# Paged sliding-window attention with rotary positions, per-sequence mixing and adapters

A Trainium2 kernel in raw Bass, and a series of changes to it. Each change is traced through the code, then its result is given.

The kernel treats 128 sequences of 32 rows as 32 tiles of four, and first mixes rows, projects, normalises and rotates each tile, scattering new key and value rows to a DRAM scratch. It then walks 64 couples of sequences: window blocks are gathered for eight sequences at a time into one of two halves of `kvbuf`, from the cache and from patched blocks. The tensor engine transposes the keys through `psK`, the scalar engine copies them into `kT`, and the values pass through `d_val` into `vnat`. In the middle of the run, each period computes scores, a softmax with its maximum, the value products, and, by turns, the projection or the adapter and final matmuls of an earlier tile. Every engine runs its own instruction stream, and counting semaphores such as `s["unit"]`, `s["unite"]`, `s["pv"]` and `s["y"]` order them.

## The inputs

The reference program's inputs, by name, type and shape:

~~~text
x: float32 [128, 32, 256]
itok_B_0_7: int32 [128]
itok_B_1_198: int32 [128]
itok_Bx257_0_4111: int32 [128, 257]
itok_B_37_3939: int32 [128]
itok_B_0_6: int32 [128]
L0_cond_weights: float32 [8, 32, 32]
L1_cond_weights: float32 [200, 32, 32]
L2_cond_Wq: float32 [256, 256]
L2_cond_Wk: float32 [128, 256]
L2_cond_Wv: float32 [128, 256]
L2_cond_Wo: float32 [256, 256]
L2_cond_q_norm_scale: float32 [32]
L2_cond_k_norm_scale: float32 [32]
L2_cond_k_blocks: float32 [4112, 4, 16, 32]
L2_cond_v_blocks: float32 [4112, 4, 16, 32]
L3_cond_W: float32 [256, 256]
L3_cond_A: float32 [8, 16, 256]
L3_cond_Bm: float32 [8, 256, 16]
L3_cond_scalings: float32 [8]
~~~

## The kernel

This version passes the check below. Parts that the changes do not touch are left out, as marked.

~~~python
from contextlib import ExitStack
import numpy as np
import concourse.bass as bass
from concourse import mybir
ALU = mybir.AluOpType
ACT = mybir.ActivationFunctionType
F32 = mybir.dt.float32
BF16 = mybir.dt.bfloat16
I32 = mybir.dt.int32
AX_X = mybir.AxisListType.X
P = 128
SEQS = 128
ROWS = 32
FEAT = 256
TILES = 32
PAIRS = TILES // 2
SPT = 4
HEADS, KVH, HD = 8, 4, 32
BLOCK = 16
BLKW = KVH * BLOCK * HD
NBLOCKS = 16 * 257
SLOTS = 257
WINDOW = 128
WB = 11
WS = 12
SPG = 8
GROUPS = SEQS // SPG
GR = SPG * WS
KEYS = WB * BLOCK
HALF = KEYS // 2
ENT = 3 * SEQS
FIRST_ENT = WINDOW // BLOCK
SKIP = 65536
ADAPTERS, RANK = 8, 16
UNITS = 4
COUPLES = SEQS // 2
CPG = SPG // 2
KV = 2 * KVH * HD
W_PARTS = (1024, 512, 512, 256, 256)
NEG = -1.0e30
EPS = 1e-6
MAGIC = 12582912.0
TWO_PI = 6.283185307179586
# ... lines 44 to 46 left out
class Chain:
    def __init__(self, engine, sem):
        self.engine, self.sem, self.base, self.n = engine, sem, 0, 0
    def mark(self, instruction):
        instruction.then_inc(self.sem, 1)
        self.n += 1
    def wait(self):
        self.engine.wait_ge(self.sem, self.base + self.n)
    def link(self, instruction):
        self.mark(instruction)
        self.wait()
    def start(self, base):
        self.base, self.n = base, 0
def spread(ap, axis, n):
    ap = ap.unsqueeze(axis)
    shape = list(ap.shape)
    shape[axis] = n
    return ap.broadcast_to(shape)
def drop(ap):
    return ap.rearrange("p o n -> p (o n)")
def wait_from(engine, sem, value):
    if isinstance(value, int) and value <= 0:
        return
    engine.wait_ge(sem, value)
def build(nc, x, subj, cond, table, lens, adapt, w0, w1, weights, qns, kns, kv, lsc, out):
    with ExitStack() as ctx:
        ctx.enter_context(nc.allow_non_contiguous_dma(reason="index columns and adapter factors"))
        def sb(name, shape, dt=F32):
            return ctx.enter_context(nc.sbuf_tensor(name, shape, dt))
        def sem(name):
            return ctx.enter_context(nc.semaphore(name))
        def dram(name, shape, dt=F32):
            return nc.dram_tensor(name, shape, dt).ap()
# ... lines 80 to 111 left out
        def tmp(n, dt=F32):
            a = q1[:, used[0]:used[0] + n]
            used[0] += n
            return a if dt == F32 else a.bitcast(dt)
# ... lines 116 to 190 left out
        psS = ctx.enter_context(nc.psum_tensor("score_banks", [P, KVH, 512], F32))
        psP = [ctx.enter_context(nc.psum_tensor(f"probT_bank{i}", [P, 512], F32)) for i in range(2)]
        psK = ctx.enter_context(nc.psum_tensor("keys_bank", [P, 512], F32))
        psZ = ctx.enter_context(nc.psum_tensor("out_bank", [P, 512], F32))
# ... lines 195 to 212 left out
        N_IDX = 11
        X_FIRST = 8
# ... lines 215 to 218 left out
        def col(v):
            return v.rearrange("(b o) -> b o", o=1)
        def bcast(v, n):
            return v.partition_broadcast(n)
        block = ctx.enter_context(nc.Block())
        @block.sync
        def _(sp):
# ... lines 226 to 266 left out
            def store(m, par):
                sp.wait_ge(s["y"], m + 1)
                sp.dma_start(out.rearrange("(t b) c f -> t (b c) f", b=SPT)[bass.ds(m, 1)].rearrange("t p f -> p (t f)"),
                             ys[:, par, :]).then_inc(s_out[par], 16)
            def values_out(grp, par):
                sp.wait_ge(s_raw[par], (grp - par) * 8 + 16)
                sp.wait_ge(s_patched[par], (grp - par) * 8 + 16)
                sp.dma_start(d_val[par].rearrange("(r t) n -> r t n", t=BLOCK),
                             kvbuf[0:GR, par, :].rearrange("p (t k n) -> p k t n", t=BLOCK, k=2)[:, 1]
                             ).then_inc(s_v_out[par], 16)
            def values_in(grp, par, first):
                sp.wait_ge(s_v_out[par], (grp - par) * 8 + 16)
                if not first:
                    sp.wait_ge(s["pv"], grp * CPG - CPG)
                keys = d_val[par].rearrange("(b k) n -> k b n", b=SPG)
                for h in range(2):
                    sp.dma_start(vnat[:, par, :, h, :], keys[HALF * h:HALF * h + HALF]).then_inc(s_v_in[par], 16)
            def step(grp, par):
                values_out(grp, par)
                if not (isinstance(grp, int) and grp == 2):
                    store(grp * 2 - 5, 1)
                store(grp * 2 - 4, 0)
                values_in(grp, par, False)
# ... lines 290 to 295 left out
            step(3, 1)
            with sp.Fori(2, GROUPS // 2) as two:
                step(two * 2, 0)
                step(two * 2 + 1, 1)
            for m in range(TILES - 5, TILES):
                store(m, m % 2)
# ... lines 302 to 304 left out
        def _(pool):
            ch = Chain(pool, s["pool_chain"])
            g = nc.gpsimd
            kw = dict(allow_small_or_imprecise_dtypes=True)
            g.iota(rel, pattern=[[1, SLOTS]], base=0, channel_multiplier=0, **kw)
            g.iota(e_plus, pattern=[[1, ENT]], base=1, channel_multiplier=0, **kw)
            g.iota(own[:], pattern=[[1, 3]], base=1, channel_multiplier=3, **kw)
            g.iota(pidx[:, 0:1], pattern=[[0, 1]], base=0, channel_multiplier=1)
            g.iota(kmt[:], pattern=[[-1, ROWS]], base=0, channel_multiplier=1, **kw)
            g.iota(iota8[:], pattern=[[1, ADAPTERS]], base=0, channel_multiplier=0, **kw)
            g.iota(iotat[:], pattern=[[1, ROWS]], base=0, channel_multiplier=0, **kw)
            g.memset(v_upper.rearrange("p (b s) -> p b s", s=3)[:, :, 1:2], 99.0)
            g.memset(v_upper.rearrange("p (b s) -> p b s", s=3)[:, :, 2:3], 0.0)
# ... lines 318 to 323 left out
            ch.mark(g.memset(bdmask[:], 1.0))
            ch.link(g.memset(maskB[:], 0.0))
            ch.mark(g.affine_select(out=ident[:], in_=ident[:], compare_op=ALU.not_equal, fill=1.0, base=0,
                                    pattern=[[-1, P]], channel_multiplier=1))
            ch.mark(g.affine_select(out=bdmask[:], in_=bdmask[:], compare_op=ALU.is_ge, fill=0.0, base=0,
                                    pattern=[[-ROWS, SPT], [0, ROWS]], channel_multiplier=1))
            ch.link(g.affine_select(out=maskB[0:64], in_=maskB[0:64], compare_op=ALU.is_ge, fill=NEG, base=-1,
                                    pattern=[[BLOCK, WB], [1, BLOCK]], channel_multiplier=-1))
            ch.mark(g.affine_select(out=maskB[0:64], in_=maskB[0:64], compare_op=ALU.is_ge, fill=NEG, base=WINDOW,
                                    pattern=[[-BLOCK, WB], [-1, BLOCK]], channel_multiplier=1))
            ch.link(g.affine_select(out=bdmask[:], in_=bdmask[:], compare_op=ALU.is_ge, fill=0.0, base=ROWS - 1,
                                    pattern=[[ROWS, SPT], [0, ROWS]], channel_multiplier=-1))
            gates_set = g.memset(gates[:], 0.0)
            gates_set.then_inc(s["consts"], 1)
            pool.wait_ge(s["consts"], 1)
            ch.mark(g.iota(negk[64:96, :], pattern=[[0, 1]], base=0, channel_multiplier=-1, **kw))
            ch.link(g.affine_select(out=maskB[64:96], in_=maskB[64:96], compare_op=ALU.not_equal, fill=NEG, base=0,
                                    pattern=[[1, WB], [0, BLOCK]], channel_multiplier=-1))
            g.memset(gates[:], 0.0).then_inc(s["masks"], 1)
            pool.wait_ge(s["ld_mix"], 32)
            for l, w in ((0, w0), (1, w1)):
                g.indirect_dma_start(mix_raw[:, l, :], None, w.rearrange("n c d -> n (c d)"),
                                     bass.IndirectOffsetOnAxis(ap=mixi[:, l:l + 1], axis=0),
                                     bounds_check=w.shape[0] - 1, oob_is_err=False).then_inc(s["mix_gather"], 16)
            def entry_gather(e):
                g.indirect_dma_start(region[:, (e + 1) % 2, :], None, kvflat,
                                     bass.IndirectOffsetOnAxis(ap=enti[:, e:e + 1], axis=0),
                                     bounds_check=NBLOCKS - 1, oob_is_err=False).then_inc(s_blk_in[(e + 1) % 2], 16)
            def gate():
                ch.wait()
                ch.mark(g.tensor_tensor(gates[0:1, 0:1], gates[0:1, 1:2], gates[0:1, 2:3], ALU.add))
            def mix_weights(n, j):
                wait_from(pool, s["l1"], n - 1)
                g.tensor_tensor(wbd[:, j].rearrange("p l (b d) -> p l b d", b=SPT),
                                spread(mixw[:, :, bass.ds(n, 1), :].rearrange("p l o d -> p l (o d)"), 2, SPT),
                                spread(bdmask[:], 1, 2), ALU.mult).then_inc(s["wbd"], 1)
            def swap(n, j):
                pool.wait_ge(s["norm"], n + 1)
                wait_from(pool,  s["roped"], n - 1)
                src = qn[:, j, :].rearrange("p (h u d) -> p h u d", u=2, d=16)
                dst = rs[:, j, :].rearrange("p (h u d) -> p h u d", u=2, d=16)
                for a, b, w in ((0, 8, 1), (8, 12, 3)):
                    ins = g.tensor_tensor(dst[:, a:b], src[:, a:b, ::-1, :],
                                          spread(drop(rope[:, bass.ds(n, 1), w, :]).rearrange("p (u d) -> p u d", u=2), 1, b - a),
                                          ALU.mult)
                ins.then_inc(s["swap"], 1)
            def scatter(n, j, first):
                if not first:
                    pool.wait_ge(s_scat[j], (n - j) * 8)
                ch.link(g.tensor_copy(rowcol[:, j:j + 1], rowidx[:, bass.ds(n, 1)]))
                pool.wait_ge(s["roped"], n + 1)
                pool.wait_ge(s["vrow"], n + 1)
                gate()
                g.indirect_dma_start(d_new, bass.IndirectOffsetOnAxis(ap=rowcol[:, j:j + 1], axis=0),
                                     stage[:, j, 256:512], None, bounds_check=ENT * BLOCK - 1, oob_is_err=False
                                     ).then_inc(s_scat[j], 16)
            def part2(i, first, weights):
                for j in range(2):
                    swap(i * 2 + j, j)
                if weights:
                    for j in range(2):
                        mix_weights(i * 2 + 6 + j, j)
                if first:
                    pool.wait_ge(s["row_in"], 16)
                    pool.wait_ge(s_blk_st[0], 16)
                    pool.wait_ge(s_blk_st[1], 32)
                for j in range(2):
                    scatter(i * 2 + j, j, first)
            def tile_in(m, par, first):
                if not first:
                    pool.wait_ge(s["scores"], m * 2 - 2)
                ch.mark(g.tensor_copy(mask4[:, par].rearrange("p q (s u t) -> p (q s) u t", s=2, u=2),
                                      spread(maskA[:, bass.ds(m * SPT, SPT), :], 2, 2)))
                ch.mark(g.tensor_copy(qs[:, par, :], qtres[:, bass.ds(m, 1), :].rearrange("p o n -> p (o n)")))
                ch.wait()
                g.tensor_tensor(gates[0:1, 0:1], gates[0:1, 1:2], gates[0:1, 2:3], ALU.add).then_inc(s["tile_in"], 1)
            def columns(grp, par):
                ch.link(g.tensor_copy(wincol[:, par, :], winidx[:, :, bass.ds(grp, 1)].rearrange("p k o -> p (k o)")))
                gate()
            def from_cache(grp, par):
                g.indirect_dma_start(kvbuf[0:GR, par, :], None, kvflat,
                                     bass.IndirectOffsetOnAxis(ap=wincol[:, par, 0:1], axis=0),
                                     bounds_check=NBLOCKS - 1, oob_is_err=False).then_inc(s_raw[par], 16)
            def from_patched(grp, par):
                pool.wait_ge(s_raw[par], (grp - par) * 8 + 16)
                gate()
                g.indirect_dma_start(kvbuf[0:GR, par, :], None, d_patched,
                                     bass.IndirectOffsetOnAxis(ap=wincol[:, par, 1:2], axis=0),
                                     bounds_check=ENT - 1, oob_is_err=False).then_inc(s_patched[par], 16)
            def fetch(grp, par):
                pool.wait_ge(s["unit"], grp * UNITS - UNITS)
                pool.wait_ge(s_v_out[par], (grp - par) * 8)
                columns(grp, par)
                from_cache(grp, par)
                from_patched(grp, par)
            ch.link(g.memset(kvbuf[0:GR].rearrange("p a n -> p (a n)"), 0.0))
            pool.wait_ge(s["mix_load"], 32)
            for j in range(2):
                mix_weights(j, j)
            pool.wait_ge(s["ent_idx"], 1)
            entry_gather(0)
            pool.wait_ge(s["trig"], 2)
            pool.wait_ge(s["mix_store"], 16)
            entry_gather(1)
            for n in range(2, 4):
                mix_weights(n, n % 2)
            pool.wait_ge(s_blk_st[1], 16)
            entry_gather(2)
            for n in range(4, 6):
                mix_weights(n, n % 2)
            part2(0, True, True)
            pool.wait_ge(s["win_in"], 32)
            for grp in range(2):
                columns(grp, grp)
                from_cache(grp, grp)
            part2(1, False, True)
            base = ch.base + ch.n
            with pool.Fori(2, PAIRS - 3) as i:
                ch.start(base + (i - 2) * 4)
                part2(i, False, True)
                assert ch.n == 4
            ch.start(base + 4 * (PAIRS - 5))
            part2(PAIRS - 3, False, False)
            part2(PAIRS - 2, False, False)
            part2(PAIRS - 1, False, False)
            for j in range(2):
                pool.wait_ge(s_scat[j], 16 * TILES // 2)
            gate()
            for grp in range(2):
                from_patched(grp, grp)
            pool.wait_ge(s["roped"], TILES)
            pool.wait_ge(s["qte"], TILES)
            pool.wait_ge(s["maskA"], 2)
            for m in range(2):
                tile_in(m, m, True)
            fetch(2, 0)
            def part3(grp, par):
                tile_in(grp * 2 - 4, 0, False)
                tile_in(grp * 2 - 3, 1, False)
                fetch(grp, par)
            base = ch.base + ch.n
            with pool.Fori(0, GROUPS // 2 - 2) as two:
                ch.start(base + two * 14)
                part3(two * 2 + 3, 1)
                part3(two * 2 + 4, 0)
                assert ch.n == 14, ch.n
            ch.start(base + 14 * (GROUPS // 2 - 2))
            part3(GROUPS - 1, 1)
            for m in range(TILES - 4, TILES):
                tile_in(m, m % 2, False)
        @block.scalar
        def _(act):
            a = nc.scalar
            act.wait_ge(s["angles"], 1)
            a.activation(sinb, ang, ACT.Sin)
            a.activation(cosb, kq, ACT.Sin, bias=halfpi[:], scale=-1.0).then_inc(s["trig"], 1)
            def xT_out(n, j):
                act.wait_ge(s["xt"], n + 1)
                wait_from(act, s["qkv"], n - 1)
                a.copy(x2T[:, j].rearrange("p c n -> p (c n)"), psT[j][:, 0:256]).then_inc(s["xte"], 1)
            def keep_x(n, j):
                act.wait_ge(s["xte"], n + 1)
                a.copy(xres[:, bass.ds(n, 1), :].rearrange("p t f -> p (t f)"),
                       x2T[:, j].rearrange("p c n -> p (c n)")).then_inc(s["xcopy"], 1)
            def squares(n, j):
                act.wait_ge(s["qkv"], n + 1)
                wait_from(act, s["sumsq"], n - 1)
                a.activation(sq[:, j, :], psQKV[j][:, 0:384], ACT.Square).then_inc(s["square"], 1)
            def values(n, j):
                wait_from(act, s["vrow"], n - 1)
                a.copy(vnew[:, j, :], psQKV[j][:, 384:512]).then_inc(s["vcopy"], 1)
            def value_rows(n, j, i):
                act.wait_ge(s["vcopy"], n + 1)
                wait_from(act, s_scat[j], i * 16)
                a.copy(stage[:, j, 384:512], vnew[:, j, :]).then_inc(s["vrow"], 1)
            def root(n, j):
                act.wait_ge(s["sumsq"], n + 1)
                wait_from(act, s["norm"], n - 1)
                a.activation(sd[:, j, :], ss[:, j, :], ACT.Sqrt, bias=epsb[:], scale=1.0 / HD).then_inc(s["root"], 1)
            def qT_out(n, j):
                act.wait_ge(s["qt"], n + 1)
                a.copy(qtres[:, bass.ds(n, 1), :].rearrange("p o (b u t) -> p u (o b) t", u=2, b=SPT),
                       psQT[j][:, 0:256].rearrange("p (u b t) -> p u b t", u=2, b=SPT)).then_inc(s["qte"], 1)
            def part2(i, s1, s2, s3, s4):
# ... lines 508 to 510 left out
                if s2:
                    squares(i * 2 + 2, 0)
                    values(i * 2 + 2, 0)
                if s4:
                    for j in range(2):
                        qT_out(i * 2 - 2 + j, j)
                if s2:
                    root(i * 2 + 2, 0)
                    squares(i * 2 + 3, 1)
                    values(i * 2 + 3, 1)
                if s1:
                    for j in range(2):
# ... lines 523 to 536 left out
            def unit_out(grp, par, u):
                act.wait_ge(s["unit"], grp * UNITS + (u + 1))
                if not (isinstance(grp, int) and grp < 2):
                    act.wait_ge(s["scores"], grp * CPG - CPG)
                a.copy(kT[:, par, :, 4 * u:4 * u + 4].rearrange("p r o -> p o r"),
                       psK[:, 0:4 * GR].rearrange("p (o r) -> p o r", o=4)).then_inc(s["unite"], 1)
            def exps(c, par, half):
                act.wait_ge(s["negmax"], c * 2 + (half + 1))
                if half == 0 and not (isinstance(c, int) and c < 2):
                    act.wait_ge(s["pt"], c * 2 - 2)
                for h in (2 * half, 2 * half + 1):
                    ins = a.activation(prob[:, par, h, :], psS[:, h, 0:KEYS], ACT.Exp, bias=negm[:, par, h:h + 1],
                                       accum_out=sums[:, par, h:h + 1])
                if half:
                    ins.then_inc(s["expd"], 1)
            def probT_out(c, par):
                act.wait_ge(s["pt"], c * 2 + 1)
                if not (isinstance(c, int) and c < 2):
                    act.wait_ge(s["pv"], c - 1)
                a.copy(probT[:, par, 0, :], psP[0][0:HALF, :]).then_inc(s["pte0"], 1)
            def heads_out(c, par, m):
                act.wait_ge(s["ot"], c + 1)
                if par == 0:
                    wait_from(act, s["wo"], m)
                a.copy(oT[:, :, 64 * par:64 * par + 64].rearrange("p u (s t) -> p u s t", s=2),
                       turned_heads.rearrange("p (s u t) -> p u s t", s=2, u=2)).then_inc(s["ote"], 1)
            def y_out(m, par):
                act.wait_ge(s["l3"], m + 1)
                if not (isinstance(m, int) and m < 2):
                    act.wait_ge(s_out[par], (m - par) * 8)
                a.copy(ys[:, par, :], psZ[:, 0:256]).then_inc(s["y"], 1)
            def period(o, k):
                known = isinstance(o, int)
                c, m, par = o * 8 + k, o * 4 + k // 2, k % 2
                first, last = known and c == 0, known and c == COUPLES - 1
                if par == 0 and not (known and m < 2):
                    y_out(m - 2, (k // 2) % 2)
                if not last:
                    exps(c + 1, 1 - par, 0)
                if not first:
                    heads_out(c - 1, 1 - par, m)
                probT_out(c, par)
                if not last:
                    exps(c + 1, 1 - par, 1)
                ahead = (k + 1) // CPG + 1
                if not (known and o * 2 + ahead >= GROUPS):
                    unit_out(o * 2 + ahead, ahead % 2, (k + 1) % CPG)
            act.wait_ge(s_blk_st[0], 16)
            act.wait_ge(s_blk_st[1], 32)
            for u in range(UNITS):
                unit_out(0, 0, u)
            for half in range(2):
                exps(0, 0, half)
            unit_out(1, 1, 0)
            for k in range(8):
                period(0, k)
            with act.Fori(1, COUPLES // 8 - 1) as o:
                for k in range(8):
                    period(o, k)
            for k in range(8):
                period(COUPLES // 8 - 1, k)
            y_out(TILES - 2, 0)
            heads_out(COUPLES - 1, 1, TILES - 1)
            y_out(TILES - 1, 1)
        @block.vector
        def _(dve):
            v = nc.vector
            ch = Chain(dve, s["dve_chain"])
            link = ch.link
            dve.wait_ge(s["consts"], 1)
            dve.wait_ge(s["ld_idx"], 16 * N_IDX)
# ... lines 608 to 621 left out
            ch.mark(v.memset(win_i[:], SKIP))
            link(v.tensor_tensor(idf[:, 1:2], idf[:, 3:4], idf[:, 0:1], ALU.subtract))
            link(v.tensor_scalar(idf[:, 2:3], idf[:, 1:2], 1.0 / BLOCK, -float(FIRST_ENT), ALU.mult, ALU.add))
            link(v.tensor_scalar(rel, rel, idf[:, 2:3], None, ALU.subtract))
# ... lines 626 to 659 left out
            def add1(n, j):
                dve.wait_ge(s["l0"], n + 1)
                wait_from(dve, s["l1"], n - 1)
                v.tensor_tensor(x1s[:, j, :], xres[:, bass.ds(n, 1), :].rearrange("p o f -> p (o f)"),
                                psMix[j][:, 0:256], ALU.add).then_inc(s["x1"], 1)
            def add2(n, j):
                dve.wait_ge(s["l1"], n + 1)
                wait_from(dve, s["xt"], n - 1)
                v.tensor_tensor(x2s[:, j, :], x1s[:, j, :], psMix[j][:, 0:256], ALU.add).then_inc(s["x2"], 1)
            def sumsq(n, j):
                dve.wait_ge(s["square"], n + 1)
                wait_from(dve, s["root"], n - 1)
                v.tensor_reduce(ss[:, j, :], sq[:, j, :].rearrange("p (h d) -> p h d", d=HD), axis=AX_X,
                                op=ALU.add).then_inc(s["sumsq"], 1)
            def norm(n, j):
                dve.wait_ge(s["root"], n + 1)
                ch.link(v.reciprocal(ri[:, j, :], sd[:, j, :]))
                wait_from(dve, s["swap"], n - 1)
                v.tensor_tensor(qn[:, j, :].rearrange("p (h d) -> p h d", d=HD),
                                psQKV[j][:, 0:384].rearrange("p (h d) -> p h d", d=HD),
                                spread(ri[:, j, :], 2, HD), ALU.mult
                                ).then_inc(s["norm"], 1)
            def rotate(n, j):
                dve.wait_ge(s["norm"], n + 1)
                for a_, b_, w in ((0, 8, 0), (8, 12, 2)):
                    ch.mark(v.tensor_tensor(rc[:, j, 32 * a_:32 * b_].rearrange("p (h d) -> p h d", d=HD),
                                            qn[:, j, 32 * a_:32 * b_].rearrange("p (h d) -> p h d", d=HD),
                                            spread(drop(rope[:, bass.ds(n, 1), w, :]), 1, b_ - a_), ALU.mult))
            def finish(n, j, i):
                ch.wait()
                dve.wait_ge(s["swap"], n + 1)
                wait_from(dve, s["qt"], n - 1)
                wait_from(dve, s_scat[j], i * 16)
                v.tensor_tensor(stage[:, j, 0:384], rc[:, j, :], rs[:, j, :], ALU.add).then_inc(s["roped"], 1)
# ... lines 694 to 751 left out
            T = lambda k: tok[:, k, :]
# ... lines 753 to 774 left out
            v.scalar_tensor_tensor(out=rows_i[:], in0=T(3), scalar=-float(SKIP), in1=T(5), op0=ALU.mult,
                                   op1=ALU.add).then_inc(s["row_idx"], 1)
            link(v.tensor_scalar(junk[:, 0:WB], entf[:, 0:WB], 0.0, None, ALU.is_gt))
            link(v.tensor_scalar(junk[:, 16:16 + WB], entf[:, 0:WB], float(SKIP - 1), None, ALU.add))
            v.scalar_tensor_tensor(out=win_i[:, 0, 0:WB], in0=junk[:, 0:WB], scalar=float(SKIP), in1=blkw[:, 0:WB],
                                   op0=ALU.mult, op1=ALU.add).then_inc(s["win_idx"], 1)
# ... lines 781 to 783 left out
            part2(1, True, True, True)
            base = ch.base + ch.n
            with dve.Fori(2, PAIRS - 2) as i:
                ch.start(base + (i - 2) * 6)
                part2(i, True, True, True)
                assert ch.n == 6
            ch.start(base + 6 * (PAIRS - 4))
            part2(PAIRS - 2, False, True, True)
            part2(PAIRS - 1, False, False, True)
            def maxes(c, par, half):
                dve.wait_ge(s["scores"], c + 1)
                v.tensor_reduce(negm[:, par, 2 * half:2 * half + 2], psS[:, 2 * half:2 * half + 2, 0:KEYS],
                                axis=AX_X, op=ALU.max, negate=True).then_inc(s["negmax"], 1)
            def inverse(c, par):
                dve.wait_ge(s["expd"], c + 1)
                v.reciprocal(rinv[:, par, :], sums[:, par, :]).then_inc(s["rinv"], 1)
            def normalise(c, par):
                dve.wait_ge(s["pv"], c + 1)
                dve.wait_ge(s["rinv"], c + 1)
                v.tensor_tensor(osb[:, par, :].rearrange("p (g d) -> p g d", g=KVH),
                                heads.rearrange("p (g d) -> p g d", g=KVH), spread(rinv[:, par, :], 2, HD), ALU.mult
                                ).then_inc(s["normed"], 1)
            def probT_out(c, par):
                dve.wait_ge(s["pt"], c * 2 + 2)
                v.tensor_copy(probT[:, par, 1, :], psP[1][0:HALF, :]).then_inc(s["pte1"], 1)
            def add3(m):
                dve.wait_ge(s["wo"], m + 1)
                v.tensor_tensor(x3T, xres[:, bass.ds(m, 1), :].rearrange("p o f -> p (o f)"), psZ[:, 0:256],
                                ALU.add).then_inc(s["x3"], 1)
            def adapt_in(m):
                dve.wait_ge(s["xa"], m + 1)
                v.tensor_tensor(xam.rearrange("p (b t) -> p b t", b=SPT),
                                psZ[:, 256:256 + P].rearrange("p (b t) -> p b t", b=SPT),
                                spread(admask[:, bass.ds(m * SPT, SPT)], 2, ROWS),
                                ALU.mult).then_inc(s["xam"], 1)
            def period(o, k):
                known = isinstance(o, int)
                c, m, par = o * 8 + k, o * 4 + k // 2, k % 2
                first, last = known and c == 0, known and c == COUPLES - 1
                if not last:
                    maxes(c + 1, 1 - par, 0)
                if not first:
                    normalise(c - 1, 1 - par)
                if par == 1 and not (known and m < 1):
                    adapt_in(m - 1)
                if not last:
                    maxes(c + 1, 1 - par, 1)
                inverse(c, par)
                probT_out(c, par)
                if par == 0 and not (known and m < 1):
                    add3(m - 1)
            dve.wait_ge(s["qte"], TILES)
# ... lines 836 to 839 left out
            for k in range(8):
                period(0, k)
            with dve.Fori(1, COUPLES // 8 - 1) as o:
                for k in range(8):
                    period(o, k)
            for k in range(8):
                period(COUPLES // 8 - 1, k)
            normalise(COUPLES - 1, 1)
            add3(TILES - 1)
            adapt_in(TILES - 1)
        @block.tensor
        def _(pe):
# ... lines 852 to 854 left out
            def mix0(n, j):
                pe.wait_ge(s["wbd"], n + 1)
                wait_from(pe, s["x2"], n - 1)
                t_.matmul(psMix[j][:, 0:256], wbd[:, j, 0, :],
                          xres[:, bass.ds(n, 1), :].rearrange("p o f -> p (o f)"), start=True, stop=True).then_inc(s["l0"], 1)
            def mix1(n, j):
                pe.wait_ge(s["x1"], n + 1)
                t_.matmul(psMix[j][:, 0:256], wbd[:, j, 1, :], x1s[:, j, :], start=True, stop=True
                          ).then_inc(s["l1"], 1)
            def xT(n, j):
                pe.wait_ge(s["x2"], n + 1)
                wait_from(pe, s["xte"], n - 1)
                for c in range(2):
                    ins = t_.transpose(psT[j][:, P * c:P * c + P], x2s[:, j, P * c:P * c + P], ident[:])
                ins.then_inc(s["xt"], 1)
            def qkv(n, j):
                pe.wait_ge(s["xte"], n + 1)
                wait_from(pe, s["norm"], n - 1)
                wait_from(pe, s["vcopy"], n - 1)
                for c in range(2):
                    ins = t_.matmul(psQKV[j][:, :], x2T[:, j, c, :], wqkvT[:, c, :], start=(c == 0), stop=(c == 1))
                ins.then_inc(s["qkv"], 1)
            def qT(n, j):
                pe.wait_ge(s["roped"], n + 1)
                wait_from(pe, s["qte"], n - 1)
                for u in range(2):
                    ins = t_.transpose(psQT[j][:, P * u:P * u + P], stage[:, j, P * u:P * u + P], ident[:])
                ins.then_inc(s["qt"], 1)
# ... lines 883 to 891 left out
                if s1:
                    for j in range(2):
                        mix1(i * 2 + 4 + j, j)
                if s2:
                    qkv(i * 2 + 3, 1)
                if s1:
                    for j in range(2):
                        xT(i * 2 + 4 + j, j)
            pe.wait_ge(s["ld_x"], 16)
            part2(-2, True, False, False)
            part2(-1, True, True, False)
            part2(0, True, True, False)
            part2(1, True, True, True)
            with pe.Fori(2, PAIRS - 2) as i:
                pe.wait_ge(s["ld_x_rest"], i * 16 - 16)
                part2(i, True, True, True)
            part2(PAIRS - 2, False, True, True)
            part2(PAIRS - 1, False, False, True)
            part2(PAIRS, False, False, True)
            pe.wait_ge(s["qte"], TILES)
            pe.wait_ge(s["norm"], TILES)
            pe.wait_ge(s["vcopy"], TILES)
            pe.wait_ge(s["w3_plus_one"], 1)
            def unit(grp, par, u):
                if not (isinstance(grp, int) and grp == 0):
                    pe.wait_ge(s["unite"], grp * UNITS + (u if isinstance(u, int) else u))
                elif u > 0:
                    pe.wait_ge(s["unite"], u)
                if u == 0:
                    pe.wait_ge(s_raw[par], (grp - par) * 8 + 16)
                    pe.wait_ge(s_patched[par], (grp - par) * 8 + 16)
                for o in range(4):
                    ins = t_.transpose(psK[:, o * GR:(o + 1) * GR],
                                       kvbuf[0:GR, par, KV * (4 * u + o):KV * (4 * u + o) + P], ident[0:GR, 0:GR])
                ins.then_inc(s["unit"], 1)
            def scores(c, k, grp, m):
                wait_from(pe, s["expd"], c)
                if k % 2 == 0:
                    pe.wait_ge(s["tile_in"], m + 1)
                if k % CPG == 0:
                    pe.wait_ge(s["unite"], grp * UNITS + UNITS)
                par, tile = (k // CPG) % 2, (k // 2) % 2
                for g_ in range(KVH):
                    t_.matmul(psS[:, g_, 0:KEYS], mask4[:, tile, k % 2, :], maskB[:].rearrange("p o i -> p (o i)"),
                              start=True, stop=True, skip_group_check=True)
                for b in range(2):
                    for g_ in range(KVH):
                        ins = t_.matmul(psS[64 * b:64 * b + 64, g_, 0:KEYS],
                                        qs[HD * g_:HD * g_ + HD, tile, P * (k % 2) + 64 * b:P * (k % 2) + 64 * b + 64],
                                        kT[HD * g_:HD * g_ + HD, par, WS * (2 * (k % CPG) + b):WS * (2 * (k % CPG) + b) + WB, :],
                                        start=False, stop=True, skip_group_check=True)
                ins.then_inc(s["scores"], 1)
            def probs_T(c, par):
                pe.wait_ge(s["expd"], c + 1)
                for h, done in enumerate((s["pte0"], s["pte1"])):
                    wait_from(pe, done, c)
                    for g_ in range(KVH):
                        ins = t_.transpose(psP[h][0:HALF, P * g_:P * g_ + P], prob[:, par, g_, HALF * h:HALF * h + HALF], ident[:])
                    ins.then_inc(s["pt"], 1)
            def values(c, k, grp, units):
                pe.wait_ge(s["pte0"], c + 1)
                pe.wait_ge(s["pte1"], c + 1)
                if k % CPG == 0:
                    pe.wait_ge(s_v_in[(k // CPG) % 2], (grp - (k // CPG) % 2) * 16 + 32)
                pe.wait_ge(s["unite"], units)
                for g_ in range(KVH):
                    for h in range(2):
                        for b in range(2):
                            ins = t_.matmul(heads[64 * b:64 * b + 64, HD * g_:HD * g_ + HD],
                                            probT[:, k % 2, h, P * g_ + 64 * b:P * g_ + 64 * b + 64],
                                            vnat[:, (k // CPG) % 2, 2 * (k % CPG) + b, h, HD * g_:HD * g_ + HD],
                                            start=(h == 0), stop=(h == 1), skip_group_check=True)
                ins.then_inc(s["pv"], 1)
            def heads_T(c, par, m):
                pe.wait_ge(s["normed"], c + 1)
                if par == 0:
                    wait_from(pe, s["xam"], m)
                else:
                    wait_from(pe, s["y"], m - 1)
                t_.transpose(turned_heads, osb[:, par, :], ident[:]).then_inc(s["ot"], 1)
            def project(m):
                pe.wait_ge(s["ote"], m * 2 + 2)
                for f in range(2):
                    for u in range(2):
                        ins = t_.matmul(psZ[:, P * f:P * f + P], woT[:, u, P * f:P * f + P], oT[:, u, :],
                                        start=(u == 0), stop=(u == 1))
                ins.then_inc(s["wo"], 1)
            def adapter(m):
                pe.wait_ge(s["x3"], m + 1)
                for f in range(2):
                    ins = t_.matmul(psZ[:, 256:256 + P], laT[:, f, :], x3T[:, P * f:P * f + P], start=(f == 0), stop=(f == 1))
                ins.then_inc(s["xa"], 1)
            def final(m, heads_before):
                pe.wait_ge(s["xam"], m + 1)
                pe.wait_ge(s["ote"], heads_before)
                for f in range(2):
                    t_.matmul(psZ[:, 0:256], x3T[:, P * f:P * f + P], w3T[:, f, :], start=(f == 0), stop=False)
                t_.matmul(psZ[:, 0:256], xam, lbT, start=False, stop=True).then_inc(s["l3"], 1)
            def period(o, k):
                known = isinstance(o, int)
                c, m, par = o * 8 + k, o * 4 + k // 2, k % 2
                first, last = known and c == 0, known and c == COUPLES - 1
                ahead = (k + 1) // CPG + 1
                units = not (known and o * 2 + ahead >= GROUPS)
                done = c + 5 if units else GROUPS * UNITS
                if not last:
                    scores(c + 1, (k + 1) % 8, o * 2 + (k + 1) // CPG, o * 4 + (k + 1) // 2)
                if not first:
                    values(c - 1, (k - 1) % 8, o * 2 + (0 if k else -1) + (k - 1) // CPG * (k > 0), done)
                if par == 1 and not (known and m < 1):
                    adapter(m - 1)
                probs_T(c, par)
                if not first:
                    heads_T(c - 1, 1 - par, m)
                if units:
                    if not first:
                        pe.wait_ge(s["normed"], c)
                    unit(o * 2 + ahead, ahead % 2, (k + 1) % CPG)
                if not (known and m < 1):
                    if par == 0:
                        project(m - 1)
                    else:
                        final(m - 1, c)
            for u in range(UNITS):
                unit(0, 0, u)
            scores(0, 0, 0, 0)
            unit(1, 1, 0)
            for k in range(8):
                period(0, k)
            with pe.Fori(1, COUPLES // 8 - 1) as o:
                for k in range(8):
                    period(o, k)
            for k in range(8):
                period(COUPLES // 8 - 1, k)
            values(COUPLES - 1, 7, GROUPS - 1, GROUPS * UNITS)
            heads_T(COUPLES - 1, 1, TILES)
            project(TILES - 1)
            adapter(TILES - 1)
            final(TILES - 1, COUPLES)
def kernel(**inputs):
    import numpy as _np
    import concourse.bacc as _bacc
    from concourse import mybir as _mybir
    from concourse.bass_utils import run_bass_kernel_spmd as _run
    i = {k: _np.asarray(v) for k, v in inputs.items()}
    t = lambda k: i["L2_cond_" + k]
    def halves(w):
        return w.reshape(w.shape[0], 2, P).transpose(2, 1, 0).reshape(P, -1)
    wq = t("Wq").reshape(KVH, 2, HD, FEAT).transpose(1, 0, 2, 3).reshape(2 * P, FEAT)
    wqkv = _np.concatenate([wq, t("Wk"), t("Wv")], axis=0)
    wo = t("Wo").reshape(FEAT, KVH, 2, HD).transpose(1, 3, 2, 0).reshape(P, -1)
    la = i["L3_cond_A"].reshape(P, FEAT)
    lb = i["L3_cond_Bm"].transpose(0, 2, 1).reshape(P, FEAT)
    weights = _np.concatenate([halves(wqkv), wo, halves(i["L3_cond_W"]), halves(la), lb], axis=1)
    kv = _np.concatenate([t(k).transpose(0, 2, 1, 3).reshape(NBLOCKS, BLOCK, KVH * HD) for k in ("k_blocks", "v_blocks")], axis=2)
    given = {"x": i["x"], "subjects": i["itok_B_0_7"], "conditions": i["itok_B_1_198"], "table": i["itok_Bx257_0_4111"],
             "lens": i["itok_B_37_3939"], "adapters": i["itok_B_0_6"], "w0": i["L0_cond_weights"], "w1": i["L1_cond_weights"],
             "weights": weights, "q_norm": t("q_norm_scale"), "k_norm": t("k_norm_scale"), "kv": kv,
             "scalings": i["L3_cond_scalings"]}
    nc = _bacc.Bacc("TRN2", target_bir_lowering=False, num_devices=1)
    arrays, args = {}, []
    for name, a in given.items():
        a = _np.ascontiguousarray(a)
        arrays[f"in_{name}"] = a
        args.append(nc.dram_tensor(f"in_{name}", a.shape, _mybir.dt.from_np(a.dtype), kind="ExternalInput").ap())
    out = nc.dram_tensor("out", (SEQS, ROWS, FEAT), _mybir.dt.float32, kind="ExternalOutput").ap()
# ... lines 1058 to 1061 left out
~~~

## The check

Each version is built for the chip and then run in the instruction-level simulator with its race detector on. The run must end, and the outputs must be finite and agree with the reference within bounds. A version can fail by a data race (a PSUM bank conflict among them), a semaphore race, a deadlock, NaN or inf, wrong values, a read of memory that it has not written, or a refusal by the build. The simulator fills memory that was never written with NaN and refuses most reads of bytes that still belong to an earlier tile.

## Change 1, to the kernel above

~~~diff
--- before.py
+++ after.py
@@ -913,10 +913,7 @@
             pe.wait_ge(s["vcopy"], TILES)
             pe.wait_ge(s["w3_plus_one"], 1)
             def unit(grp, par, u):
-                if not (isinstance(grp, int) and grp == 0):
-                    pe.wait_ge(s["unite"], grp * UNITS + (u if isinstance(u, int) else u))
-                elif u > 0:
-                    pe.wait_ge(s["unite"], u)
+                wait_from(pe, s["unite"], grp * UNITS + u)
                 if u == 0:
                     pe.wait_ge(s_raw[par], (grp - par) * 8 + 16)
                     pe.wait_ge(s_patched[par], (grp - par) * 8 + 16)
~~~

The change replaces the two-branch wait on `s["unite"]` at the head of `unit` with a single `wait_from` call on `grp * UNITS + u`. Two things are to be checked: whether `wait_from` yields the needed threshold, or no wait, for each constant and loop-valued `grp`, and whether each `unit` overwrites `psK` only after `unit_out` has copied the previous unit.

`wait_from` returns early only for `isinstance(value, int) and value <= 0`; any other value reaches `engine.wait_ge(sem, value)`. The constant calls give 0 to 3 for group 0, 4 for `unit(1, 1, 0)`, 5 to 12 in `period(0, k)` and 61 to 63 in the last eight periods. Inside `pe.Fori(1, COUPLES // 8 - 1)` the group is `o * 2 + ahead`, not a Python integer, so the wait is emitted. Only 0 emits none, the case that `elif u > 0` excluded, and the old inner conditional gave `u` on both arms.

Number the units i = 4 * grp + u. Unit i raises `s["unit"]` to i + 1 with its last transpose. `unit_out` waits for `grp * UNITS + (u + 1)`, copies `psK[:, 0:4 * GR]`, and on completion raises `s["unite"]` to i + 1. Unit i waits for i, so copy i - 1 has finished reading the bank. While units remain, both engines handle unit c + 5 in period c, and copy c + 4 is issued before period c, so no wait looks ahead.

Verdict: it passes the check.

Result: the version passed the check.

## Change 2, to the kernel above

~~~diff
--- before.py
+++ after.py
@@ -997,7 +997,7 @@
                 if not last:
                     scores(c + 1, (k + 1) % 8, o * 2 + (k + 1) // CPG, o * 4 + (k + 1) // 2)
                 if not first:
-                    values(c - 1, (k - 1) % 8, o * 2 + (0 if k else -1) + (k - 1) // CPG * (k > 0), done)
+                    values(c - 1, (k - 1) % 8, o * 2 + (k - 1) // CPG, done)
                 if par == 1 and not (known and m < 1):
                     adapter(m - 1)
                 probs_T(c, par)
~~~

The change shortens the group number that `period` on the tensor engine passes to `values` to `o * 2 + (k - 1) // CPG`. Two things are to be checked: whether the expression gives the group of couple `c - 1` for every `k`, including `k = 0`, and whether the resulting `s_v_in` threshold matches the half of `vnat` that `values` reads.

Couple `c - 1` is 8o + k - 1 and a group holds `CPG` = 4 couples, so its group is 2o plus the floor of (k - 1) / 4. Python's `//` floors: -1 for k = 0, 0 for k = 1 to 4, 1 for k = 5 to 7. The removed terms gave -1 at k = 0 through `(0 if k else -1)`, with the quotient switched off by `(k > 0)`, and the plain quotient elsewhere. The values agree for all eight k.

`values` uses `grp` only under `if k % CPG == 0`, where its own `k` is `(k - 1) % 8`: 0 in period 8o + 1 and 4 in period 8o + 5. The groups there are 2o and 2o + 1, and both thresholds come to 32(o + 1), on `s_v_in[0]` and `s_v_in[1]`. `values_in` adds 32 per load, two DMAs of 16, and this is load o + 1 of its half. The next load of that half first waits for `s["pv"]` at `grp * CPG - CPG`, the end of the group being read, so it lends no early increments. The half, `(k // CPG) % 2`, is the group's parity.

Verdict: it passes the check.

Result: the version passed the check.

## Change 3, to the kernel above

~~~diff
--- before.py
+++ after.py
@@ -405,8 +405,6 @@
                                      bass.IndirectOffsetOnAxis(ap=wincol[:, par, 0:1], axis=0),
                                      bounds_check=NBLOCKS - 1, oob_is_err=False).then_inc(s_raw[par], 16)
             def from_patched(grp, par):
-                pool.wait_ge(s_raw[par], (grp - par) * 8 + 16)
-                gate()
                 g.indirect_dma_start(kvbuf[0:GR, par, :], None, d_patched,
                                      bass.IndirectOffsetOnAxis(ap=wincol[:, par, 1:2], axis=0),
                                      bounds_check=ENT - 1, oob_is_err=False).then_inc(s_patched[par], 16)
@@ -416,7 +414,6 @@
                 columns(grp, par)
                 from_cache(grp, par)
                 from_patched(grp, par)
-            ch.link(g.memset(kvbuf[0:GR].rearrange("p a n -> p (a n)"), 0.0))
             pool.wait_ge(s["mix_load"], 32)
             for j in range(2):
                 mix_weights(j, j)
@@ -463,11 +460,11 @@
                 fetch(grp, par)
             base = ch.base + ch.n
             with pool.Fori(0, GROUPS // 2 - 2) as two:
-                ch.start(base + two * 14)
+                ch.start(base + two * 12)
                 part3(two * 2 + 3, 1)
                 part3(two * 2 + 4, 0)
-                assert ch.n == 14, ch.n
-            ch.start(base + 14 * (GROUPS // 2 - 2))
+                assert ch.n == 12, ch.n
+            ch.start(base + 12 * (GROUPS // 2 - 2))
             part3(GROUPS - 1, 1)
             for m in range(TILES - 4, TILES):
                 tile_in(m, m % 2, False)
@@ -967,7 +964,7 @@
                 if par == 0:
                     wait_from(pe, s["xam"], m)
                 else:
-                    wait_from(pe, s["y"], m - 1)
+                    wait_from(pe, s["y"], m)
                 t_.transpose(turned_heads, osb[:, par, :], ident[:]).then_inc(s["ot"], 1)
             def project(m):
                 pe.wait_ge(s["ote"], m * 2 + 2)
@@ -1024,7 +1021,7 @@
             for k in range(8):
                 period(COUPLES // 8 - 1, k)
             values(COUPLES - 1, 7, GROUPS - 1, GROUPS * UNITS)
-            heads_T(COUPLES - 1, 1, TILES)
+            heads_T(COUPLES - 1, 1, TILES - 1)
             project(TILES - 1)
             adapter(TILES - 1)
             final(TILES - 1, COUPLES)
~~~

The change drops the `s_raw` wait and `gate()` from `from_patched` and the `kvbuf` memset, adjusts the chain counts, and alters the `s["y"]` thresholds reached through `heads_T`. Two things are to be checked: whether every `kvbuf` row that `unit` and `values_out` read has been written, and whether `s["y"]` can reach `m` without work the tensor engine issues after that `heads_T`.

`unit` transposes `kvbuf[0:GR, par, ...]`, all 96 rows: eight sequences of `WS` = 12 slots. `v.memset(win_i[:], SKIP)` puts 65536 in every slot, beyond `NBLOCKS - 1` = 4111 and `ENT - 1` = 383, and the cache's block numbers go to `win_i[:, 0, 0:WB]`, 11 slots; the `junk` operands prepared beside it are `WB` wide too. With `oob_is_err=False` both gathers skip the twelfth slot, and the deleted memset was its writer. `unit(0, 0, 0)` reads the fill in 8 of 96 rows and puts NaN in 32 of 384 columns of `psK`. `scores` slices `WB` slots, so these columns reach no output; what the check meets is the NaN of unwritten memory in `psK` itself.

In period 2, `heads_T(1, 1, 1)` waits for `s["y"]` 1, which needs `final(0, 3)` from period 3 of the same engine: a deadlock. `fetch(2, 0)` also issues two unordered gathers into the same rows. Both come later: the periods follow the group-0 units, and `fetch(2, 0)` waits for `s["unit"]` 4, after unit 0 was copied out of `psK`.

Verdict: it produces NaN or inf.

Result: the version produced NaN or inf.

~~~text
NonfiniteError: keys_bank has 4096 nan elements, 8.333333333333332%
~~~
